# A change to a kernel

A Trainium2 kernel in raw Bass. Each change is traced through the code before it is run; then its result is given, and at the end why.

## The inputs

From the reference program:

~~~python
kernel_name = 'mk_perceiver_d1_seqx_r4_8b0b00'
~~~

The reference program's inputs, by name, type and shape:

~~~text
x: float32 [128, 32, 256]
ctx_1024: float32 [128, 257, 256]
mask_BxSxS2_ff0: float32 [128, 32, 257]
L0_xattn_Wq: float32 [256, 256]
L0_xattn_bq: float32 [256]
L0_xattn_Wk: float32 [256, 256]
L0_xattn_bk: float32 [256]
L0_xattn_Wv: float32 [256, 256]
L0_xattn_bv: float32 [256]
L0_xattn_Wo: float32 [256, 256]
L0_xattn_bo: float32 [256]
L0_attn_W_in: float32 [784, 256]
L0_attn_conv_w: float32 [768, 4]
L0_attn_conv_b: float32 [768]
L0_attn_A_param: float32 [16]
L0_attn_dt_bias: float32 [16]
L0_attn_W_out: float32 [256, 256]
L0_ffn_w_router: float32 [8, 256]
L0_ffn_w_gate: float32 [8, 256, 704]
L0_ffn_w_up: float32 [8, 256, 704]
L0_ffn_w_down: float32 [8, 704, 256]
~~~

## The kernel

This version passes the check below. Parts that the changes do not touch are left out, as marked.

~~~python
import concourse.bass as bass
from concourse import mybir
from contextlib import ExitStack
F32 = mybir.dt.float32
F32R = mybir.dt.float32r
I32 = mybir.dt.int32
U32 = mybir.dt.uint32
ALU = mybir.AluOpType
ACT = mybir.ActivationFunctionType
AX = mybir.AxisListType
P = 128
B, Q, S, D = 128, 32, 257, 256
H, HD = 16, 16
E, F, TOPK = 8, 704, 2
NH = D // P
SP = S + 1
TB = P // Q
# ... lines 18 to 20 left out
NG = H // HG
GW = HG * HD
TC = 2
LAST = TC * P
KC = 4
NC = 3 * D // P
# ... lines 27 to 32 left out
assert NSLOT % 2 == 1
# ... lines 34 to 38 left out
PARAMS = dict(wq=NH * D, wk=NH * D, wv=NH * D, wo=NH * D, wdt=NH * H, wout=NH * D,
              wrt=NH * E, bq=NH, bk=NH, bv=NH, bo=D, convw=NC * KC, convb=NC, apar=H, dtb=H)
CONSTS = dict(ident=P, sel=Q, hm=HG, dm=HG, er=D, ep=D, trib=P, tris=P, ones=P, gt=Q, le=Q,
              bm8=P // HD, iota8=E, tok=2 * TOPK, nhalf=1, eps=1)
# ... lines 43 to 50 left out
def held(eng, met, *waits):
    for _, value in waits:
        if not isinstance(value, int):
# ... lines 54 to 57 left out
def at_least(eng, sem, value):
    if not isinstance(value, int) or value > 0:
        eng.wait_ge(sem, value)
def perceiver(nc, xd, ctxd, ctxl, maskd, pard, wxbcd, cond, padd, wgd, wud, wdd, outd):
# ... lines 62 to 66 left out
    with keep:
# ... lines 68 to 73 left out
        assert TCOL * 4 <= 3 * NH * D
# ... lines 75 to 79 left out
        def cst(name):
            a, b = CCOL[name]
            return con[:, a:b]
        attend(nc, xd, ctxd, ctxl, maskd, pard, wxbcd, cond, padd, wgd, wud, wdd, d_high, d_low, zbuf, table, outd, con, cst, wg, wu, wd,
               par, tab, info, tab_in, info_done, w_in, wd_in)
        spare = [par[:, TCOL * 4:], con[:, CCOL["er"][0]:CCOL["tris"][1]]]
        experts(nc, zbuf, outd, cst, spare, wg, wu, wd, d_low, tab, info, tab_in, info_done, w_in, wd_in)
def runs(i):
    return not isinstance(i, int) or 0 <= i < NT
def attend(nc, xd, ctxd, ctxl, maskd, pard, wxbcd, cond, padd, wgd, wud, wdd, d_high, d_low, zbuf, table, outd, con, cst, wg, wu, wd,
           par, tab, info, tab_in, info_done, w_in, wd_in):
    own = ExitStack()
    with own:
# ... lines 93 to 103 left out
        def prm(name):
            a, b = PCOL[name]
            return par[:, a:b]
        def halves(name):
            return prm(name).rearrange("p (a n) -> p a n", a=NH)
        wq, wk, wv, wo = (halves(n) for n in ("wq", "wk", "wv", "wo"))
        wdt, wout, wrt = (halves(n) for n in ("wdt", "wout", "wrt"))
        ident, ones = cst("ident"), cst("ones")
        room = wd[:, :, :, :].rearrange("p e c d -> p (e c d)").bitcast(F32)
        used = [0]
        def part(n):
            used[0] += n
            assert used[0] <= E * FC * D
            return room[:, used[0] - n:used[0]]
        ctx = part(TB * NH * SP).rearrange("p (b c t) -> p b c t", b=TB, c=NH)
# ... lines 119 to 122 left out
        msk = part(TB * S).rearrange("p (b t) -> p b t", b=TB)
# ... lines 124 to 149 left out
        dtv = sb("dtv", [P, 11, H])
# ... lines 151 to 154 left out
        sv = sb("sv", [P, 8, TOPK])
        ri = sb("ri", [P, 3, TOPK], I32)
        pay = sb("pay", [P, TOPK, 4], I32)
        tokf = sb("tokf", [P, 2 * TOPK])
        spare = wg[:, :, :, :].rearrange("p e c n -> p (e c n)")
        cut = [0]
        def carve(n):
            cut[0] += n
            assert cut[0] <= E * NH * F
            return spare[:, cut[0] - n:cut[0]]
        wxbc = carve(NH * 3 * D).rearrange("p (a n) -> p a n", a=NH)
        ctl = carve(NH * B).rearrange("p (a n) -> p a n", a=NH)
        xp = carve(NC * (Q + KC - 1)).rearrange("p (c l) -> p c l", c=NC)
        cv = carve(2 * NC * Q).rearrange("p (k c l) -> p k c l", k=2, c=NC)
# ... lines 169 to 175 stand in the diff
        SC = [ps(f"sc{r}") for r in range(NG)]
        PT = ps("pt")
        M = ps("m")
        OT = K[:, 0:NH * 2 * Q].rearrange("p (a h q) -> p a h q", a=NH, h=2)
        RP = K[0:2 * H, NH * 2 * Q:NH * 2 * Q + Q]
        M2 = M[:, 0:NH * P].rearrange("p (a n) -> p a n", a=NH)
        M2K = M[:, NH * P:2 * NH * P].rearrange("p (a n) -> p a n", a=NH)
        RK = M[:, 2 * H:2 * H + E]
        raw_in, raw_high, raw_low, raw_out = sem("raw_in"), sem("raw_high"), sem("raw_low"), sem("raw_out")
        par_in, con_in, ctl_in, pad_in = sem("par_in"), sem("con_in"), sem("ctl_in"), sem("pad_in")
        wxbc_in = sem("wxbc_in")
        hi_done, lo_done, wh_done, wl_done = sem("hi_done"), sem("lo_done"), sem("wh_done"), sem("wl_done")
        ctx_in = [sem(f"ctx_in{b}") for b in range(TB)]
        msk_in = [sem(f"msk_in{b}") for b in range(TB)]
# ... lines 190 to 194 left out
        pt_ready, pt_done = sem("pt_ready"), sem("pt_done")
# ... lines 196 to 205 left out
        dt_ready, dt_done, nabs_done, u_done, soft, a_done = (sem("dt_ready"), sem("dt_done"), sem("nabs_done"),
                                                              sem("u_done"), sem("soft"), sem("a_done"))
        cum_ready, ep_done, en_done, c2_ready = sem("cum_ready"), sem("ep_done"), sem("en_done"), sem("c2_ready")
        norm_done, rn_done, yn_done = sem("norm_done"), sem("rn_done"), sem("yn_done")
        ynT_ready, ynT_done, y_ready, x2_done = sem("ynT_ready"), sem("ynT_done"), sem("y_ready"), sem("x2_done")
        st3, mv3, var3, rstd3, z3_done = sem("st3"), sem("mv3"), sem("var3"), sem("rstd3"), sem("z3_done")
        z3T_ready, z3T_done, lg_ready, lg_done = sem("z3T_ready"), sem("z3T_done"), sem("lg_ready"), sem("lg_done")
        top_done, index_done, expert_done, oh_done, mm_done, diff_done, gate_e = (
            sem("top_done"), sem("index_done"), sem("expert_done"), sem("oh_done"), sem("mm_done"), sem("diff_done"),
            sem("gate_e"))
        ranked, rank_done, gate_sum, whole, col_done, row_a, row_b = (
            sem("ranked"), sem("rank_done"), sem("gate_sum"), sem("whole"), sem("col_done"), sem("row_a"), sem("row_b"))
        pay_done, chosen_done = sem("pay_done"), sem("chosen_done")
# ... lines 219 to 224 stand in the diff
        def steps(eng, tile):
            for i in range(4):
                tile(i)
            with eng.Fori(4, NT - 3) as i:
                tile(i)
            for i in range(NT - 3, NT + 3):
                tile(i)
        def with_pieces(eng, tile):
            for i in range(4):
                tile(i)
            tile(4, 0)
            with eng.Fori(5, 4 + PIECES) as i:
                tile(i, i - 4)
            for i in range(4 + PIECES, NT + 3):
                tile(i)
        def following(i, b, by=1):
            return i + (b + by) // TB, (b + by) % TB
        @block.sync
        def _(sp):
            def load_ctx(i, b):
                if not (isinstance(i, int) and i == 0):
                    sp.wait_ge(lo_done, 4 * i + b - 3)
                sp.dma_start(ctx[:, b:b + 1], ctxd[:, bass.ds(4 * i + b, 1), :, :]).then_inc(ctx_in[b], 16)
            def load_mask(i, b):
                if not (isinstance(i, int) and i == 0):
# ... lines 250 to 254 left out
            def load_x(i):
                if not (isinstance(i, int) and i == 0):
                    sp.wait_ge(z1_done, i)
                sp.dma_start(xt[:, :], xd[bass.ds(P * i, P), :]).then_inc(xt_in, 16)
            def load_residual(j):
                if not (isinstance(j, int) and j == 0):
# ... lines 261 to 273 left out
            for b in range(1, TB):
# ... lines 275 to 293 left out
            def tile(i, k=None):
                if k is not None:
                    load_piece(k)
                for b in range(TB):
                    if runs(i + 1):
                        load_ctx(i + 1, b)
                        load_mask(i + 1, b)
                    if b == 2 and runs(i) and not (isinstance(i, int) and i == 0):
                        load_residual(i)
                    if b == 3 and runs(i - 2):
                        store_z3(i - 2)
                    if b == 3 and runs(i + 3):
                        load_x(i + 3)
# ... lines 307 to 313 stand in the diff
            tile(4, 0)
            load_expert(1)
            with sp.Fori(5, 3 + E) as i:
                tile(i, i - 4)
                load_expert(i - 3)
            with sp.Fori(3 + E, 4 + PIECES) as i:
                tile(i, i - 4)
            for i in range(4 + PIECES, NT):
                tile(i)
            sp.wait_ge(o_ready, B)
            sp.wait_ge(px_done, 2 * B)
            sp.wait_ge(raw_out, 32 * PIECES)
            for e in range(E):
# ... lines 327 to 335 left out
        def _(pe):
            def mm(out, lhsT, rhs, start=True, stop=True):
                return nc.tensor.matmul(out, lhsT, rhs, start=start, stop=stop)
            def last_values():
# ... lines 340 to 342 left out
                for a in range(NH):
                    for c in range(NH):
                        mm(M2[:, a, :], wv[:, c, a * P:(a + 1) * P], ctl[:, c, :], c == 0, c == NH - 1)
                    for c in range(NH):
                        last = mm(M2K[:, a, :], wk[:, c, a * P:(a + 1) * P], ctl[:, c, :], c == 0, c == NH - 1)
                last.then_inc(vl_ready, 1)
            def project_k(i, b):
# ... lines 350 to 352 left out
                if isinstance(n, int) and n < 3:
# ... lines 354 to 356 left out
                for a in range(NH):
                    for c in range(NH):
                        for k, (w, x) in enumerate(((wkh, hi), (wkh, lo), (wkl, hi))):
                            last = mm(K2[:, a, :], w[:, c, a * P:(a + 1) * P], x[:, c, 0:LAST],
                                      c == 0 and k == 0, c == NH - 1 and k == 2)
                last.then_inc(k_ready, 1)
            def project_v(i, b):
                n = 4 * i + b
                hi, lo = ctx_hi[:, b % 2], ctx_lo[:, b % 2]
                if isinstance(n, int) and n < 2:
                    at_least(pe, v_done, n)
                else:
                    pe.wait_ge(pt_done, 2 * n - 2)
                for t in range(TC):
                    for c in range(NH):
                        for k, (x, w) in enumerate(((hi, wvh), (hi, wvl), (lo, wvh))):
                            last = mm(V_[:, t * D:(t + 1) * D], x[:, c, t * P:(t + 1) * P], w[:, c, :],
                                      c == 0 and k == 0, c == NH - 1 and k == 2)
                last.then_inc(v_ready, 1)
            def scores(i, b):
# ... lines 377 to 379 left out
                if b == 1 and runs(i - 2):
                    pe.wait_ge(a_done, i - 1)
                for r in range(NG):
                    rows = slice(r * Q, (r + 1) * Q)
                    for a in range(NH):
                        last = mm(SC[r][a * 2 * Q:(a + 1) * 2 * Q, 0:S], qbd[rows, b % 2, a, :], kT[rows, b % 2, a, 0:S])
                    last.then_inc(s_ready, 1)
            def transpose_probs(i, b, d):
# ... lines 388 to 391 left out
                for g in (2 * d, 2 * d + 1):
                    for t in range(TC):
                        o = ((g % 2) * TC + t) * P
                        last = nc.tensor.transpose((PT, V_)[d][:, o:o + P], pr[:, g, t * P:(t + 1) * P], ident)
                last.then_inc(pt_ready, 1)
            def weigh_values(i, b):
                n = 4 * i + b
                pe.wait_ge(pt_done, 2 * n + 2)
# ... lines 400 to 403 left out
                for a in range(NH):
                    for t in range(TC):
                        for r in range(NG):
                            mm(OT[r * Q:(r + 1) * Q, a, :, :], v[:, b % 2, t, a * P + r * Q:a * P + (r + 1) * Q],
                               pT[:, r, t, a * 2 * Q:(a + 1) * 2 * Q], t == 0, t == TC - 1)
                pe.wait_ge(px_done, 2 * n + 2)
                mm(RP, px[:, b % 2].rearrange("p k a g h -> p (k a g h)"), cst("sel")).then_inc(o_ready, 1)
# ... lines 411 to 417 left out
            def queries(i):
                pe.wait_ge(z1T_done, i + 1)
                for a in range(NH):
                    for c in range(NH):
                        last = mm(M2[:, a, :], wq[:, c, a * P:(a + 1) * P], z1T[:, c, :], c == 0, c == NH - 1)
                last.then_inc(q_ready, 1)
            def expand(j):
                pe.wait_ge(rp_done, 4 * (j + 1))
                for k, e in enumerate(("er", "ep")):
                    for a in range(NH):
                        o = (k * NH + a) * P
                        last = mm(M[:, o:o + P], cst(e)[:, a * P:(a + 1) * P], rp[:, :])
                last.then_inc(ex_ready, 1)
            def project_out(j):
                pe.wait_ge(aT_done, NH * (j + 1))
                for a in range(NH):
                    last = mm(M[:, 0:D], aT[:, a, :], wo[:, a, :], a == 0, a == NH - 1)
# ... lines 435 to 438 left out
            def project_dt(j):
                pe.wait_ge(z2T_done, j + 1)
                for a in range(NH):
                    last = mm(M[:, 0:H], z2T[:, a, :], wdt[:, a, :], a == 0, a == NH - 1)
                last.then_inc(dt_ready, 1)
            def sum_a(j):
                pe.wait_ge(a_done, j + 1)
                mm(M[:, 0:H], cst("trib"), dtv[:, 5, :]).then_inc(cum_ready, 1)
            def sum_decay_and_rank(j, k):
                if runs(j):
                    pe.wait_ge(en_done, j + 1)
                    last = mm(M[:, 0:H], cst("trib"), dtv[:, 7, :])
                if runs(k):
                    pe.wait_ge(mm_done, k + 1)
                    pe.wait_ge(chosen_done, k + 1)
                    mm(RK, cst("tris"), lg[:, 2, :], True, False)
                    last = mm(RK, ones, chosen[:, :], False, True)
                last.then_inc(c2_ready, 1)
            def turn_y(j):
                pe.wait_ge(yn_done, j + 1)
                transpose2(yn, ynT_ready)
            def project_y(j):
                pe.wait_ge(ynT_done, j + 1)
                for a in range(NH):
                    last = mm(M[:, 0:D], ynT[:, a, :], wout[:, a, :], a == 0, a == NH - 1)
                last.then_inc(y_ready, 1)
            def turn_z3(j):
                pe.wait_ge(z3_done, j + 1)
                transpose2(z3, z3T_ready)
            def router(j):
                pe.wait_ge(z3T_done, j + 1)
# ... lines 470 to 503 stand in the diff
                        pe.wait_ge(en_done, i - 1)
                    if isinstance(i, int) and i == 1:
                        pe.wait_ge(z1T_done, 3)
                    expand(i - 1)
                if b == 1 and runs(i - 2):
                    if runs(i - 1):
                        pe.wait_ge(x1_done, i)
                    else:
                        pe.wait_ge(chosen_done, i - 1)
                    turn_y(i - 2)
                if b == 2 and runs(i + 1):
                    if runs(i - 1):
                        pe.wait_ge(z2T_done, i)
                    queries(i + 1)
                if b == 3 and runs(i - 2):
                    router(i - 2)
            def turn_b(i, b):
                if b == 0 and (runs(i - 2) or runs(i - 3)):
                    if runs(i - 1):
# ... lines 523 to 529 stand in the diff
                    if runs(i + 1):
                        pe.wait_ge(qs_done, NH * (i + 2))
                    project_dt(i - 1)
                if b == 3 and runs(i + 2):
# ... lines 534 to 540 stand in the diff
            def turn_c(i, b):
                if b == 0 and runs(i - 1):
                    if runs(i - 2):
                        pe.wait_ge(norm_done, i - 1)
                    if runs(i - 3):
                        pe.wait_ge(chosen_done, i - 1)
                    project_out(i - 1)
                if b == 1 and runs(i - 1):
                    if runs(i - 2):
                        pe.wait_ge(x2_done, i - 1)
                    turn_z2(i - 1)
                if b == 2 and runs(i - 2):
# ... lines 553 to 564 stand in the diff
                    turn_c(*((i, b - 1) if b else (i - 1, TB - 1)))
                    if runs(two[0]):
                        project_k(*two)
                        project_v(*two)
                    turn_a(i, b)
                    if runs(i):
                        weigh_values(i, b)
                    if runs(nxt[0]):
                        transpose_probs(*nxt, 0)
                    turn_b(i, b)
                    if runs(nxt[0]):
                        transpose_probs(*nxt, 1)
                    if runs(two[0]):
                        scores(*two)
# ... lines 579 to 596 left out
            mm(M[:, 0:E], ones, chosen[:, :]).then_inc(cnt_ready, 1)
            pe.wait_ge(plan, PLAN)
            for k in range(2):
                last = mm(M[0:1, (k + 1) * P:(k + 2) * P], tl[:, 3 + k:4 + k], ident)
            last.then_inc(plan_ready, 1)
        @block.scalar
        def _(act):
            def copy(out, in_, **kw):
                return nc.scalar.activation(out, in_, ACT.Copy, **kw)
            def split_high(i, b):
# ... lines 607 to 609 left out
                copy(ctx_hi[:, b % 2].rearrange("p c t -> p (c t)"), ctx[:, b].rearrange("p c t -> p (c t)")
                     ).then_inc(hi_done, 1)
            def take_values(i, b):
# ... lines 613 to 615 left out
                copy(v[:, b % 2, :, :].rearrange("p t d -> p (t d)"), V_[:, :]).then_inc(v_done, 1)
            def exponentials(i, b, *groups):
                n = 4 * i + b
                for g in groups:
# ... lines 620 to 624 left out
                    nc.scalar.activation(pr[:, g, :], sm[:, g, :], ACT.Exp, bias=nmx[:, g:g + 1], scale=-1.0,
                                         accum_out=rsum[:, g:g + 1]).then_inc(exp_done, 1)
            def take_probs(i, b, d):
# ... lines 628 to 631 left out
                copy(pT[:, 2 * d:2 * d + 2, :, :].rearrange("p g t n -> p (g t n)"), (PT, V_)[d][:, :]).then_inc(pt_done, 1)
            def take_rp(i, b):
# ... lines 634 to 638 left out
                copy(rp[0:2 * H, b * Q:(b + 1) * Q], RP).then_inc(rp_done, 1)
            def take2(dst, ready, done, j):
                act.wait_ge(ready, j + 1)
                copy(dst[:, :, :], M2).then_inc(done, 1)
            def take_z1T(i):
                take2(z1T, z1T_ready, z1T_done, i)
            def keep(j):
                act.wait_ge(x1_done, j + 1)
                at_least(act, x2_done, j)
                copy(xk[:, :], x1[:, :]).then_inc(kept, 1)
            def decays(j):
                act.wait_ge(cum_ready, j + 1)
                at_least(act, rn_done, j)
                nc.scalar.activation(dtv[:, 6, :], M[:, 0:H], ACT.Exp).then_inc(ep_done, 1)
                nc.scalar.activation(dtv[:, 7, :], M[:, 0:H], ACT.Exp, scale=-1.0).then_inc(en_done, 1)
            def soft_exp(j):
                act.wait_ge(nabs_done, j + 1)
                nc.scalar.activation(dtv[:, 2, :], dtv[:, 1, :], ACT.Exp).then_inc(u_done, 1)
# ... lines 657 to 667 stand in the diff
                copy(y0[:, :], M[:, 0:D]).then_inc(ssd_act, 1)
            def take_z2T(j):
                take2(z2T, z2T_ready, z2T_done, j)
            def take_ynT(j):
                take2(ynT, ynT_ready, ynT_done, j)
            def take_z3T(j):
                take2(z3T, z3T_ready, z3T_done, j)
            def piece_high(k):
                act.wait_ge(raw_in, 16 * (k + 1))
                at_least(act, raw_out, 32 * k)
                copy(raw_hi.bitcast(F32R), raw).then_inc(raw_high, 1)
            def tile(i, k=None):
                for b in range(TB):
                    nxt, two, three = following(i, b), following(i, b, 2), following(i, b, 3)
                    if runs(three[0]):
                        split_high(*three)
                    if b == 2 and runs(i - 1):
                        keep(i - 1)
                    if runs(nxt[0]):
# ... lines 687 to 692 stand in the diff
                        take_z3T(i - 2)
                    if runs(nxt[0]):
# ... lines 695 to 702 stand in the diff
                        take_ynT(i - 2)
                    if runs(two[0]):
                        take_values(*two)
                    if runs(nxt[0]):
                        take_probs(*nxt, 0)
                    if b == 3 and runs(i + 2):
                        take_z1T(i + 2)
                    if b != 0 and runs(i):
                        take_rp(i, b)
                    if runs(nxt[0]):
# ... lines 713 to 718 stand in the diff
            copy(wkh[:, :, :], wk).then_inc(wh_done, 1)
            copy(wvh[:, :, :], wv).then_inc(wh_done, 1)
            split_high(0, 0)
            take_z1T(0)
            split_high(0, 1)
            take_values(0, 0)
            split_high(0, 2)
            exponentials(0, 0, 0, 1, 2, 3)
            take_values(0, 1)
            take_probs(0, 0, 0)
            take_probs(0, 0, 1)
            take_z1T(1)
            with_pieces(act, tile)
        @block.vector
        def _(dve):
            V = nc.vector
            def take_keys(i, b, *chunks):
# ... lines 736 to 738 left out
                for a in chunks:
                    V.tensor_scalar(kT[:, b % 2, a, 0:LAST], K2[:, a, :], prm("bk")[:, a:a + 1], None, ALU.add
                                    ).then_inc(k_done, 1)
            def maxima(i, b, *groups):
                n = 4 * i + b
                for g in groups:
# ... lines 745 to 748 left out
                    V.tensor_tensor_reduce(sm[:, g, :], SC[g][:, 0:S], msk[:, b, :], -1.0, 3.0e38, ALU.add, ALU.min,
# ... lines 750 to 758 left out
            def first_head(i, b):
# ... lines 760 to 762 left out
                V.tensor_scalar(om[:, :, :], OT[:, :, 0, :], own2[:, 0:1], None, ALU.mult).then_inc(om_done, 1)
            def second_head(i, b):
                n = 4 * i + b
                dve.wait_ge(om_done, n + 1)
                V.scalar_tensor_tensor(ou[:, :, b * Q:(b + 1) * Q], OT[:, :, 1, :], own2[:, 1:2], om[:, :, :],
                                       ALU.mult, ALU.add).then_inc(ou_done, 1)
# ... lines 769 to 775 left out
            def take_queries(i):
                dve.wait_ge(q_ready, i + 1)
                at_least(dve, qbd_done, 4 * i)
                for a in range(NH):
                    V.tensor_scalar(qs[:, a, :], M2[:, a, :], prm("bq")[:, a:a + 1], float(HD) ** -0.5,
                                    ALU.add, ALU.mult).then_inc(qs_done, 1)
            def weigh(j):
                dve.wait_ge(ex_ready, j + 1)
                dve.wait_ge(ou_done, 4 * (j + 1))
                EX = M[:, :].rearrange("p (k a n) -> p k a n", k=2, a=NH)
                V.tensor_tensor(t1[:, :, :], EX[:, 0], ou[:, :, :], ALU.mult).then_inc(t_done, 1)
                V.tensor_tensor(t2[:, :, :].rearrange("p a (b q) -> p a b q", b=TB),
                                EX[:, 1].rearrange("p a (b q) -> p a b q", b=TB),
                                vl[:, :, bass.ds(TB * j, TB)].unsqueeze(3).broadcast_to([P, NH, TB, Q]),
                                ALU.mult).then_inc(t_done, 1)
            def attention_out(j):
                dve.wait_ge(t_done, 2 * (j + 1))
                at_least(dve, wo_ready, j)
                for a in range(NH):
                    V.scalar_tensor_tensor(aT[:, a, :], t1[:, a, :], prm("bv")[:, a:a + 1], t2[:, a, :],
                                           ALU.add, ALU.add).then_inc(aT_done, 1)
            def residual1(j):
# ... lines 798 to 801 left out
                V.tensor_tensor(x1[:, :], M[:, 0:D], xr[:, :], ALU.add).then_inc(x1_done, 1)
# ... lines 803 to 805 left out
            def soft_in(j):
                dve.wait_ge(dt_ready, j + 1)
                V.tensor_tensor(dtv[:, 0, :], M[:, 0:H], prm("dtb"), ALU.add).then_inc(dt_done, 1)
                dve.wait_ge(dt_done, j + 1)
                V.tensor_scalar(dtv[:, 10, :], dtv[:, 0, :], 0.0, None, ALU.max).then_inc(soft_max, 1)
                V.scalar_tensor_tensor(dtv[:, 1, :], dtv[:, 0, :], -1.0, dtv[:, 0, :], ALU.mult, ALU.min
                                       ).then_inc(nabs_done, 1)
            su, sy, sw = dtv[:, 2, :], dtv[:, 4, :], dtv[:, 3, :]
            sr, sp_y, sp_sum, ss = (SC[1][:, SP + k * H:SP + (k + 1) * H] for k in range(4))
            def softplus_add(j):
                dve.wait_ge(u_done, j + 1)
                dve.wait_ge(soft_max, j + 1)
                V.tensor_scalar(sr, su, 2.0, None, ALU.add).then_inc(soft, 1)
# ... lines 819 to 821 left out
            def softplus_ratio(j):
                dve.wait_ge(soft, NSOFT * j + 2)
                V.tensor_tensor(sy, su, ss, ALU.mult).then_inc(soft, 1)
                V.tensor_tensor(sp_y, su, ss, ALU.mult).then_inc(soft, 1)
            def softplus_square(j):
                dve.wait_ge(soft, NSOFT * j + 4)
                V.tensor_tensor(sw, sp_y, sy, ALU.mult).then_inc(soft, 1)
            def softplus_series(j, first, last):
                if first == 0:
                    dve.wait_ge(soft, NSOFT * j + 5)
                    V.tensor_scalar(ss, sw, 1.0 / ATANH[0], None, ALU.mult).then_inc(soft, 1)
                for k in range(max(first, 1), last):
                    dve.wait_ge(soft, NSOFT * j + 5 + k)
                    V.scalar_tensor_tensor(ss, ss, 1.0 / ATANH[k], sw, ALU.add, ALU.mult).then_inc(soft, 1)
            def softplus_log(j):
                dve.wait_ge(soft, NSOFT * j + NSOFT - 1)
                V.scalar_tensor_tensor(ss, ss, 1.0, sy, ALU.add, ALU.mult).then_inc(soft, 1)
            def softplus_sum(j):
                dve.wait_ge(soft, NSOFT * j + NSOFT)
                V.scalar_tensor_tensor(sp_sum, ss, 2.0, dtv[:, 10, :], ALU.mult, ALU.add).then_inc(soft_sum, 1)
            def softplus_end(j):
                dve.wait_ge(soft_sum, j + 1)
                at_least(dve, cum_ready, j)
                V.tensor_tensor(dtv[:, 5, :], sp_sum, prm("apar"), ALU.mult).then_inc(a_done, 1)
            def norms(j):
                dve.wait_ge(c2_ready, j + 1)
                dve.wait_ge(ep_done, j + 1)
                V.tensor_tensor(dtv[:, 8, :], M[:, 0:H], dtv[:, 6, :], ALU.mult).then_inc(norm_done, 1)
                dve.wait_ge(norm_done, j + 1)
                V.reciprocal(dtv[:, 9, :], dtv[:, 8, :]).then_inc(rn_done, 1)
            def scale_y(j):
                dve.wait_ge(rn_done, j + 1)
                at_least(dve, ynT_ready, j)
                V.tensor_tensor(yn[:, :].rearrange("p (h d) -> p h d", h=H), y0[:, :].rearrange("p (h d) -> p h d", h=H),
                                dtv[:, 9, :].unsqueeze(2).broadcast_to([P, H, HD]), ALU.mult).then_inc(yn_done, 1)
            def residual2(j):
# ... lines 858 to 861 left out
                V.tensor_tensor(x2[:, :], M[:, 0:D], xk[:, :], ALU.add).then_inc(x2_done, 1)
                held(dve, (init, 2), (x2_done, j + 1))
                statistics(x2[:, :], 2, j, st3, mv3, z3_done)
            def normalise3(j):
# ... lines 866 to 868 left out
                V.tensor_scalar(z3[:, :], x2[:, :], mv[:, 2, 0:1], rs[:, 2, 1:2], ALU.subtract, ALU.mult
                                ).then_inc(z3_done, 1)
            def normalise2(j):
                dve.wait_ge(rstd2, j + 1)
                at_least(dve, z2T_ready, j)
                V.tensor_scalar(z2[:, :], x1[:, :], mv[:, 1, 0:1], rs[:, 1, 1:2], ALU.subtract, ALU.mult
                                ).then_inc(z2_done, 1)
            def take_logits(j):
                dve.wait_ge(lg_ready, j + 1)
                V.tensor_copy(lg[:, 0, :], M[:, 0:E]).then_inc(lg_done, 1)
# ... lines 879 to 888 left out
            def select_one_hot(j):
                dve.wait_ge(expert_done, j + 1)
                V.tensor_tensor(oh[:, :, :], cst("iota8").unsqueeze(1).broadcast_to([P, TOPK, E]),
                                sv[:, 2, :].unsqueeze(2).broadcast_to([P, TOPK, E]), ALU.is_equal).then_inc(oh_done, 1)
            def select_both(j):
                dve.wait_ge(oh_done, j + 1)
                at_least(dve, chosen_done, j + 1)
                V.tensor_tensor(lg[:, 2, :], oh[:, 0, :], oh[:, 1, :], ALU.add).then_inc(mm_done, 1)
            def take_ranks(j):
                dve.wait_ge(c2_ready, j + 2)
                V.tensor_tensor(ohr[:, :, :], oh[:, :, :], RK.unsqueeze(1).broadcast_to([P, TOPK, E]), ALU.mult
                                ).then_inc(ranked, 1)
                V.tensor_tensor(chosen[:, :], chosen[:, :], lg[:, 2, :], ALU.add).then_inc(chosen_done, 1)
            def place(j):
                gate = pay[:, :, 2:3].bitcast(F32).rearrange("p k c -> p (k c)")
                dve.wait_ge(ranked, j + 1)
                V.tensor_reduce(sv[:, 3, :], ohr[:, :, :], AX.X, ALU.add).then_inc(rank_done, 1)
                dve.wait_ge(gate_e, j + 1)
                V.tensor_scalar(sv[:, 4, 0:1], sv[:, 1, 0:1], 1.0, None, ALU.add).then_inc(gate_sum, 1)
                dve.wait_ge(rank_done, j + 1)
                V.tensor_copy(ri[:, 0, :], sv[:, 3, :]).then_inc(whole, 1)
                V.tensor_scalar(sv[:, 5, :], sv[:, 3, :], float(TCOL), None, ALU.mult).then_inc(row_a, 1)
# ... lines 911 to 918 left out
                V.scalar_tensor_tensor(sv[:, 6, :], sv[:, 2, :], float(TPE), sv[:, 5, :], ALU.mult, ALU.add
# ... lines 920 to 922 left out
                V.tensor_tensor(gate[:, 1:2], gate[:, 0:1], sv[:, 1, 0:1], ALU.mult).then_inc(pay_done, 1)
                V.tensor_scalar(tokf[:, :], tokf[:, :], float(P), None, ALU.add).then_inc(pay_done, 1)
                dve.wait_ge(col_done, j + 1)
                dve.wait_ge(row_b, j + 1)
                V.scalar_tensor_tensor(ri[:, 2, :], ri[:, 1, :], 1.0 - P * TCOL, sv[:, 6, :], ALU.mult, ALU.add
                                       ).then_inc(pay_done, 1)
            def plan_tiles():
                k = [0]
                def link(ins):
                    k[0] += 1
                    ins.then_inc(plan, 1)
                    if k[0] < PLAN:
                        dve.wait_ge(plan, k[0])
                number = cst("tok")[:, 0:1]
                dve.wait_ge(cnt_ready, 1)
                link(V.tensor_scalar(cnti[:, :], M[:, 0:E], float(P - 1), None, ALU.add))
                link(V.tensor_scalar(cnti[:, :], cnti[:, :], P.bit_length() - 1, None, ALU.logical_shift_right))
                link(V.tensor_copy(cnt[:, 0, :], cnti[:, :]))
                link(V.tensor_tensor_scan(cnt[:, 1, :], ones[:, 0:E], cnt[:, 0, :], 0.0, ALU.mult, ALU.add))
                link(V.tensor_scalar(past[:, 0, :], cnt[:, 1, :], number, None, ALU.is_le))
                link(V.tensor_tensor(past[:, 1, :], past[:, 0, :], cnt[:, 0, :], ALU.mult))
                link(V.tensor_reduce(tl[:, 0:2], past[:, :, :], AX.X, ALU.add))
                link(V.tensor_tensor(tl[:, 2:3], number, tl[:, 1:2], ALU.subtract))
                link(V.scalar_tensor_tensor(tl[:, 3:4], tl[:, 0:1], float(TPE), tl[:, 2:3], ALU.mult, ALU.add))
                link(V.tensor_scalar(tl[:, 4:5], tl[:, 0:1], float(E - 1), None, ALU.min))
# ... lines 948 to 985 stand in the diff
                    soft_now = b == 3 and runs(i - 1)
                    pick_now = b == 3 and runs(i - 2)
                    if runs(nxt[0]):
                        maxima(*nxt, 0, 1)
                    if soft_now:
                        softplus_add(i - 1)
                    if runs(nxt[0]):
                        maxima(*nxt, 2)
                    if soft_now:
                        softplus_inverse(i - 1)
                    if runs(nxt[0]):
                        maxima(*nxt, 3)
                    if soft_now:
# ... lines 999 to 1036 left out
                    if runs(i):
                        first_head(i, b)
                    if pick_now:
                        select_index(i - 2)
                    if runs(i):
                        second_head(i, b)
                    if soft_now:
                        softplus_end(i - 1)
                    if pick_now:
                        select_number(i - 2)
                        select_one_hot(i - 2)
                        select_both(i - 2)
                    if b == 0 and runs(i - 2):
                        norms(i - 2)
# ... lines 1051 to 1063 stand in the diff
            dve.wait_ge(con_in, 16)
            V.tensor_tensor(own2[:, :], cst("hm")[:, 0:2], cst("hm")[:, 2:4], ALU.add).then_inc(own_done, 1)
            V.tensor_copy(tokf[:, :], cst("tok")).then_inc(init, 1)
            dve.wait_ge(init, 2)
            statistics1(0)
            for k, (w, h, l) in enumerate(((wk, wkh, wkl), (wv, wvh, wvl))):
                dve.wait_ge(wh_done, k + 1)
                V.tensor_tensor(l[:, :, :], w, h[:, :, :].bitcast(F32), ALU.subtract).then_inc(wl_done, 1)
            dve.wait_ge(vl_ready, 1)
            V.tensor_copy(vl[:, :, :], M2).then_inc(vl_done, 1)
            for a in range(NH):
                V.tensor_scalar(kl[:, a, :], M2K[:, a, :], prm("bk")[:, a:a + 1], None, ALU.add).then_inc(vl_done, 1)
            take_queries(0)
            statistics1(1)
# ... lines 1078 to 1085 left out
        def _(pool):
            G = nc.gpsimd
            def power(k, j, s_mv, s_var, s_rstd):
                pool.wait_ge(s_mv, j + 1)
                G.tensor_tensor(rs[:, k, 0:1], mv[:, k, 1:2], cst("eps"), ALU.add).then_inc(s_var, 1)
                pool.wait_ge(s_var, j + 1)
                G.tensor_tensor(rs[:, k, 1:2], rs[:, k, 0:1], cst("nhalf"), ALU.pow).then_inc(s_rstd, 1)
            def normalise(k, src, dst, j, s_mv, s_var, s_rstd, s_turned, s_done):
                power(k, j, s_mv, s_var, s_rstd)
                held(pool, (con_in, 16), (s_rstd, j + 1), (s_turned, j))
                G.tensor_scalar(dst[:, :], src[:, :], mv[:, k, 0:1], rs[:, k, 1:2], ALU.subtract, ALU.mult
# ... lines 1097 to 1104 left out
            def lay_queries(i, b):
# ... lines 1106 to 1108 left out
                G.tensor_tensor(qbd[:, b % 2].rearrange("p a (h q) -> p a h q", h=2),
                                qs[:, :, b * Q:(b + 1) * Q].unsqueeze(2).broadcast_to([P, NH, 2, Q]),
                                own2[:, :].unsqueeze(1).unsqueeze(3).broadcast_to([P, NH, 2, Q]), ALU.mult
                                ).then_inc(qbd_done, 1)
                G.tensor_copy(kT[:, b % 2, :, LAST:SP], kl[:, :, bass.ds(n, 1)].broadcast_to([P, NH, SP - LAST])
                              ).then_inc(last_done, 1)
            def last_probs(i, b):
                n = 4 * i + b
                pool.wait_ge(rec_done, n + 1)
                G.tensor_tensor(rr[:, 1, :], pr[:, :, LAST], rr[:, 0, :], ALU.mult).then_inc(pl_done, 1)
                pool.wait_ge(pl_done, n + 1)
                at_least(pool, o_ready, n - 1)
                for k in range(2):
                    G.tensor_tensor(px[:, b % 2, k].rearrange("p a g h -> p g a h"),
                                    rr[:, k, :].unsqueeze(2).unsqueeze(3).broadcast_to([P, NG, NH, 2]),
                                    cst("dm").rearrange("p (a h) -> p a h", a=NH).unsqueeze(1)
                                    .broadcast_to([P, NG, NH, 2]), ALU.mult).then_inc(px_done, 1)
            def add_bias(j):
                pool.wait_ge(xr_in, 16 * (j + 1))
                G.tensor_tensor(xr[:, :], xr[:, :], prm("bo"), ALU.add).then_inc(xb_done, 1)
# ... lines 1129 to 1137 left out
            def tile(i, k=None):
                for b in range(TB):
# ... lines 1140 to 1175 left out
def experts(nc, zbuf, outd, cst, spare, wg, wu, wd, d_low, tab, info, tab_in, info_done, w_in, wd_in):
    own = ExitStack()
    with own:
# ... lines 1179 to 1182 left out
        ident = cst("ident")
# ... lines 1184 to 1188 left out
        assert spare[1].shape[1] >= FC * P
# ... lines 1190 to 1227 left out
        def turn(t, s):
            return t // 2 if isinstance(t, int) else (t - s) // 2
        @block.sync
        def _(sp):
            def load_low(t, s):
                e = nc.sync.value_load(expert_of(t), min_val=0, max_val=E - 1)
                at_least(sp, y_ready, t - 1)
                sp.dma_start(dl[:, s].rearrange("p c n -> p (c n)").bitcast(F32).unsqueeze(1),
# ... lines 1236 to 1244 left out
        def _(pe):
            def mm(out, lhsT, rhs, start=True, stop=True):
                return nc.tensor.matmul(out, lhsT, rhs, start=start, stop=stop)
            def turn_z(t, s):
                pe.wait_ge(zg_in[s], 16 * (t // 2 + 1) if isinstance(t, int) else 16 * ((t - s) // 2 + 1))
# ... lines 1250 to 1253 left out
            def product(out, x, w, first, last):
                (xh, xl), (wh, wl) = x, w
                for k, (a, b) in enumerate(((xh, wh), (xh, wl), (xl, wh))):
                    ins = mm(out, a, b, first and k == 0, last and k == 2)
                return ins
# ... lines 1259 to 1357 left out
        def _(dve):
# ... lines 1359 to 1372 left out
            def gate_up(t):
# ... lines 1374 to 1376 left out
                V.tensor_tensor(hb[:, 0:F].rearrange("p (f n) -> p f n", f=2), sg[:, :, :], UB[:, :, 0:FH], ALU.mult
# ... lines 1378 to 1399 left out
        def _(pool):
            G = nc.gpsimd
            def owners(dst, t, done):
                col = G.value_load(info[0:1, 0, bass.ds(t, 1)], min_val=0, max_val=TCOL - 1)
                G.tensor_copy(dst.unsqueeze(1), tab[:, bass.ds(col, 1), :]).then_inc(done, 1)
# ... lines 1405 to 1410 left out
            def scatter(t, s):
                held(pool, (tab_in, 16), (oi_done, t + 1), (y_done, t + 1), (y_out, 16 * t))
                G.indirect_dma_start(outd[:, :], bass.IndirectOffsetOnAxis(oi[:, s, 1:2].bitcast(U32), 0),
                                     yb[:, s, :], None, compute_op=ALU.add).then_inc(y_out, 16)
# ... lines 1415 to 1436 left out
def kernel(**inputs):
# ... lines 1438 to 1443 left out
    def wide(x):
        return np.broadcast_to(x.reshape(1, -1), (P, x.size))
    w_in = a["L0_attn_W_in"].T
    packed = dict(wq=rows(a["L0_xattn_Wq"].T), wk=rows(a["L0_xattn_Wk"].T), wv=rows(a["L0_xattn_Wv"].T),
# ... lines 1448 to 1451 left out
                  convb=a["L0_attn_conv_b"].reshape(NC, P).T, apar=wide(a["L0_attn_A_param"]),
# ... lines 1453 to 1457 left out
    const = dict(ident=p == m, sel=p % Q == q, hm=p // HD % HG == np.arange(HG),
                 bm=p // HD == np.arange(2 * HG), dm=p // Q == np.arange(HG), er=ch // HD == p,
                 ep=ch // HD == p - H, trib=(p // Q == m // Q) & (p <= m), tris=p < m, ones=p + m >= 0,
                 gt=p > q, le=p <= q, bm8=p // HD == np.arange(P // HD), iota8=p * 0 + np.arange(E),
# ... lines 1462 to 1484 left out
~~~

## The check

Each version is built for the chip and then run in the instruction-level simulator with its race detector on. The run must end, and the outputs must be finite and agree with the reference within bounds. A version can fail by a data race, a semaphore race, a deadlock, NaN or inf, wrong values, a read of memory that it has not written, or a refusal by the build. The simulator fills memory that was never written with NaN and refuses most reads of bytes that still belong to an earlier tile. The race detector takes semaphore waits and drains, with what follows from them, as order. Queue order serves between TensorE's matmuls and transposes, except in the row-tile case below; on another engine it does not order a compute instruction's write after an earlier compute instruction's read, whatever the distance. It also counts as data races, when nothing orders them, two engines on one PSUM bank and 32-partition quadrant, reads included; two matmuls from different row tiles of one tiling mode into one bank and quadrant; and two Pool instructions in which different Q7 cores both read or both write the same 16 partitions, the cores being counted from each operand's start partition. A wait on an engine's compute instruction covers its earlier compute instructions. Most reads of SBUF or PSUM bytes last written under another tensor's name are refused, padding included.

## Change 1, to the kernel above

~~~diff
--- before.py
+++ after.py
@@ -169,7 +169,6 @@
         cT = carve(NC * Q).rearrange("p (c l) -> p c l", c=NC)
         cbd = carve(NH * 8 * Q).rearrange("p (a h l) -> p a h l", a=NH, h=8)
         gs, at_, ls, ws = (carve(H * Q)[0:Q].rearrange("p (h l) -> p h l", h=H) for _ in range(4))
-        w4 = carve(H * P)[0:Q].rearrange("p (h b l) -> p h b l", h=H, b=TB)
         xs = carve(D)[0:Q]
         K, V_ = ps("k"), ps("v_p")
         K2 = K[:, 0:NH * LAST].rearrange("p (a t) -> p a t", a=NH)
@@ -219,6 +218,7 @@
         ssd_pe, ssd_act, ssd_dve = sem("ssd_pe"), sem("ssd_act"), sem("ssd_dve")
         init, soft_sum, soft_max = sem("init"), sem("soft_sum"), sem("soft_max")
         NSOFT = len(ATANH) + 6
+        SSD_X, SSD_A, SSD_C = 2, 3, 12
         PLAN = 10
         cnt_ready, plan, plan_ready = sem("cnt_ready"), sem("plan"), sem("plan_ready")
         block = own.enter_context(nc.Block(no_gpsimd_drain=True))
@@ -307,7 +307,7 @@
                 if k is not None:
                     store_piece(k)
             tile(0), tile(1), tile(2)
-            sp.wait_ge(ssd_act, 4)
+            sp.wait_ge(ssd_act, 3)
             sp.wait_ge(vl_done, 3)
             tile(3)
             load_expert(0)
@@ -470,34 +470,36 @@
                 for a in range(NH):
                     last = mm(M[:, 0:E], z3T[:, a, :], wrt[:, a, :], a == 0, a == NH - 1)
                 last.then_inc(lg_ready, 1)
-            def ssd():
+            def ssd_project():
                 pe.wait_ge(wxbc_in, 16)
-                pe.wait_ge(a_done, 1)
-                pe.wait_ge(norm_done, 1)
+                pe.wait_ge(dt_done, 1)
                 for c in range(NC):
                     for a in range(NH):
                         last = mm(M[:, c * Q:(c + 1) * Q], wxbc[:, a, c * P:(c + 1) * P], z2T[:, a, 0:Q],
                                   a == 0, a == NH - 1)
                 last.then_inc(ssd_pe, 1)
-                pe.wait_ge(ssd_dve, 11)
+            def ssd_sums(n):
+                pe.wait_ge(pt_done, 2 * n - 1)
+                pe.wait_ge(ssd_dve, SSD_A)
+                mm(PT[0:Q, :], cst("gt")[0:Q, :], at_[:, :, :].rearrange("p h l -> p (h l)")).then_inc(ssd_pe, 1)
+            def ssd_mix():
+                pe.wait_ge(norm_done, 1)
+                pe.wait_ge(ssd_dve, SSD_C)
                 for a in range(NH):
                     last = mm(M[0:Q, a * 8 * Q:(a + 1) * 8 * Q], cT[:, 2 + a, :],
                               cbd[:, a, :, :].rearrange("p h l -> p (h l)"))
                 last.then_inc(ssd_pe, 1)
-                pe.wait_ge(ssd_act, 1)
-                pe.wait_ge(ssd_dve, 12)
-                mm(M[0:Q, :], cst("gt")[0:Q, :], at_[:, :, :].rearrange("p h l -> p (h l)")).then_inc(ssd_pe, 1)
-                pe.wait_ge(ssd_act, 2)
+                pe.wait_ge(ssd_dve, SSD_C + 1)
                 for a in range(NH):
                     last = nc.tensor.transpose(M[0:Q, a * P:(a + 1) * P], cT[:, 4 + a, :], ident)
                 last.then_inc(ssd_pe, 1)
+                pe.wait_ge(ssd_act, 2)
+                pe.wait_ge(ssd_dve, SSD_C + 2)
+                for h in range(H):
+                    for b in range(TB):
+                        last = mm(M[b * Q:(b + 1) * Q, h * HD:(h + 1) * HD], ws[:, h, :], xs[:, h * HD:(h + 1) * HD])
+                last.then_inc(ssd_pe, 1)
                 pe.wait_ge(ssd_act, 3)
-                pe.wait_ge(ssd_dve, 14)
-                for h in range(H):
-                    last = mm(M[:, h * HD:(h + 1) * HD], w4[:, h, :, :].rearrange("p b l -> p (b l)"),
-                              xs[:, h * HD:(h + 1) * HD])
-                last.then_inc(ssd_pe, 1)
-                pe.wait_ge(ssd_act, 4)
             def turn_a(i, b):
                 if b == 0 and runs(i - 1):
                     if runs(i - 2):
@@ -523,7 +525,7 @@
                         pe.wait_ge(t_done, 2 * i)
                     sum_decay_and_rank(i - 2, i - 3)
                     if isinstance(i, int) and i == 2:
-                        ssd()
+                        ssd_mix()
                 if b == 1 and runs(i - 2):
                     project_y(i - 2)
                 if b == 2 and runs(i - 1):
@@ -534,7 +536,7 @@
                     if runs(i - 2):
                         pe.wait_ge(lg_done, i - 1)
                     elif runs(i - 1):
-                        pe.wait_ge(dt_done, i)
+                        pe.wait_ge(ssd_dve, SSD_X)
                     else:
                         pe.wait_ge(qs_done, NH * (i + 2))
                     turn_z1(i + 2)
@@ -553,12 +555,16 @@
                     if runs(i - 1):
                         pe.wait_ge(dt_done, i)
                     turn_z3(i - 2)
+                if b == 2 and isinstance(i, int) and i == 1:
+                    ssd_project()
                 if b == 3 and runs(i - 1):
                     if runs(i + 2):
                         pe.wait_ge(z1T_done, i + 3)
                     elif runs(i - 2):
                         pe.wait_ge(lg_done, i - 1)
                     sum_a(i - 1)
+                    if isinstance(i, int) and i == 1:
+                        ssd_sums(TB * (i + 1) + 1)
             def tile(i):
                 for b in range(TB):
                     nxt, two = following(i, b), following(i, b, 2)
@@ -657,11 +663,10 @@
             def gate_exp(j):
                 act.wait_ge(diff_done, j + 1)
                 nc.scalar.activation(sv[:, 1, 0:1], sv[:, 0, 0:1], ACT.Exp).then_inc(gate_e, 1)
-            def ssd():
+            def ssd_exp():
                 act.wait_ge(ssd_pe, 2)
-                copy(gs[:, :, :].rearrange("p h l -> p (h l)"), M[0:Q, :]).then_inc(ssd_act, 1)
-                act.wait_ge(ssd_pe, 3)
-                nc.scalar.activation(ls[:, :, :].rearrange("p h l -> p (h l)"), M[0:Q, :], ACT.Exp).then_inc(ssd_act, 1)
+                nc.scalar.activation(ls[:, :, :].rearrange("p h l -> p (h l)"), PT[0:Q, :], ACT.Exp).then_inc(ssd_act, 1)
+            def ssd_out():
                 act.wait_ge(ssd_pe, 4)
                 copy(xs, M[0:Q, 0:D]).then_inc(ssd_act, 1)
                 act.wait_ge(ssd_pe, 5)
@@ -687,6 +692,8 @@
                         exponentials(*nxt, 0)
                     if b == 0 and runs(i - 2):
                         decays(i - 2)
+                    if b == 0 and isinstance(i, int) and i == 2:
+                        ssd_exp()
                     if b == 2 and runs(i - 1):
                         take_z2T(i - 1)
                     if b == 3 and runs(i - 2):
@@ -695,8 +702,6 @@
                         exponentials(*nxt, 1, 2, 3)
                     if b == 0 and runs(i - 3):
                         gate_exp(i - 3)
-                    if b == 0 and isinstance(i, int) and i == 2:
-                        ssd()
                     if b == 1 and k is not None:
                         piece_high(k)
                     if b == 1 and runs(i - 2):
@@ -713,6 +718,8 @@
                         take_probs(*nxt, 1)
                     if b == 0 and runs(i):
                         take_rp(i, b)
+                    if b == 0 and isinstance(i, int) and i == 2:
+                        ssd_out()
                     if b == 2 and runs(i - 1):
                         soft_exp(i - 1)
             act.wait_ge(par_in, 16)
@@ -948,38 +955,41 @@
                 dve.wait_ge(plan_ready, 1)
                 V.tensor_copy(info[0:1, :, :], M[0:1, P:3 * P].rearrange("p (k n) -> p k n", k=2)[:, :, 0:NSLOT + 1]
                               ).then_inc(info_done, 1)
-            def ssd():
-                k = [0]
-                def link(ins):
-                    k[0] += 1
-                    ins.then_inc(ssd_dve, 1)
-                    dve.wait_ge(ssd_dve, k[0])
+            ssd_steps = [0]
+            def ssd_step(ins):
+                ssd_steps[0] += 1
+                ins.then_inc(ssd_dve, 1)
+                dve.wait_ge(ssd_dve, ssd_steps[0])
+            def ssd_conv():
+                le = cst("le")[0:Q, :].unsqueeze(1).broadcast_to([Q, H, Q])
                 dve.wait_ge(ssd_pe, 1)
-                link(V.memset(xp[:, :, 0:KC - 1], 0.0))
-                link(V.tensor_copy(xp[:, :, KC - 1:], M[:, 0:NC * Q].rearrange("p (c l) -> p c l", c=NC)))
+                ssd_step(V.memset(xp[:, :, 0:KC - 1], 0.0))
+                ssd_step(V.tensor_copy(xp[:, :, KC - 1:], M[:, 0:NC * Q].rearrange("p (c l) -> p c l", c=NC)))
+                assert ssd_steps[0] == SSD_X
+                dve.wait_ge(a_done, 1)
+                ssd_step(V.tensor_tensor(at_, dtv[0:Q, 5, :].unsqueeze(2).broadcast_to([Q, H, Q]), le, ALU.mult))
+                assert ssd_steps[0] == SSD_A
                 taps = prm("convw").rearrange("p (c k) -> p c k", k=KC)
                 def tap(n):
                     return taps[:, :, n:n + 1].broadcast_to([P, NC, Q])
-                link(V.tensor_tensor(cv[:, 0], xp[:, :, 0:Q], tap(0), ALU.mult))
+                ssd_step(V.tensor_tensor(cv[:, 0], xp[:, :, 0:Q], tap(0), ALU.mult))
                 for n in range(1, KC):
-                    link(V.tensor_tensor(cv[:, 1], xp[:, :, n:n + Q], tap(n), ALU.mult))
-                    link(V.tensor_tensor(cv[:, 0], cv[:, 0], cv[:, 1], ALU.add))
-                link(V.tensor_tensor(cT, cv[:, 0], prm("convb").unsqueeze(2).broadcast_to([P, NC, Q]), ALU.add))
+                    ssd_step(V.tensor_tensor(cv[:, 1], xp[:, :, n:n + Q], tap(n), ALU.mult))
+                    ssd_step(V.tensor_tensor(cv[:, 0], cv[:, 0], cv[:, 1], ALU.add))
+                ssd_step(V.tensor_tensor(cT, cv[:, 0], prm("convb").unsqueeze(2).broadcast_to([P, NC, Q]), ALU.add))
                 n8 = P // HD
                 for a in range(NH):
                     last = V.tensor_tensor(cbd[:, a], cT[:, a, :].unsqueeze(1).broadcast_to([P, n8, Q]),
                                            cst("bm8").unsqueeze(2).broadcast_to([P, n8, Q]), ALU.mult)
-                link(last)
+                ssd_step(last)
+                assert ssd_steps[0] == SSD_C
+            def ssd_weights():
                 le = cst("le")[0:Q, :].unsqueeze(1).broadcast_to([Q, H, Q])
-                link(V.tensor_tensor(at_, dtv[0:Q, 5, :].unsqueeze(2).broadcast_to([Q, H, Q]), le, ALU.mult))
-                dve.wait_ge(ssd_act, 2)
-                link(V.tensor_tensor(ws, gs, ls, ALU.mult))
-                for h in range(H):
-                    last = V.tensor_tensor(w4[:, h], ws[:, h, :].unsqueeze(1).broadcast_to([Q, TB, Q]),
-                                           cst("le")[0:Q, :].unsqueeze(1).broadcast_to([Q, TB, Q]), ALU.mult)
-                link(last)
-                assert k[0] == 14, k[0]
-                dve.wait_ge(ssd_act, 4)
+                dve.wait_ge(ssd_pe, 3)
+                ssd_step(V.tensor_tensor(gs, M[0:Q, :].rearrange("p (h l) -> p h l", h=H), le, ALU.mult))
+                dve.wait_ge(ssd_act, 1)
+                ssd_step(V.tensor_tensor(ws, gs, ls, ALU.mult))
+                dve.wait_ge(ssd_act, 3)
             def tile(i):
                 for b in range(TB):
                     nxt, two = following(i, b), following(i, b, 2)
@@ -1051,13 +1061,15 @@
                     if b == 0 and runs(i - 3):
                         take_ranks(i - 3)
                     if b == 0 and isinstance(i, int) and i == 2:
-                        ssd()
+                        ssd_weights()
                     if b == 0 and runs(i - 2):
                         scale_y(i - 2)
                     if b == 1 and runs(i - 2):
                         residual2(i - 2)
                     if b == 2 and runs(i - 1):
                         soft_in(i - 1)
+                    if b == 3 and isinstance(i, int) and i == 1:
+                        ssd_conv()
             V.memset(chosen[:, :], 0.0).then_inc(chosen_done, 1)
             V.memset(rp[:, :], 0.0).then_inc(blank_rows, 1)
             V.memset(pay[:, :, :].rearrange("p k c -> p (k c)"), 0).then_inc(init, 1)
~~~

### Trace

1. The diff, hunk by hunk.
   - Carving: `w4` goes, so only `xs` moves inside the `wg` room.
   - Constants `SSD_X, SSD_A, SSD_C = 2, 3, 12` appear.
   - Sync: the wait before `tile(3)` drops from `ssd_act` 4 to 3.
   - TensorE: `ssd` splits into `ssd_project` (bank M, 192 columns), `ssd_sums` (bank PT, rows 0:32) and `ssd_mix` (bank M; the last products become 32-row outputs per `b`).
   - `turn_b`: at b == 0, i == 2 calls `ssd_mix`; at b == 3 the wait `dt_done` becomes `ssd_dve` >= 2.
   - `turn_c`: `ssd_project` at (1,2), `ssd_sums(9)` at (1,3).
   - ScalarE: `ssd_exp` reads PT, `ssd_out` writes `xs` and `y0`. `ssd_exp` follows `decays` and `ssd_out` follows `take_rp`, both in (2,0).
   - VectorE: `ssd_conv` ends (1,3); `ssd_weights` sits in (2,0) after `norms`.

2. Step counts on `ssd_dve`. The memset is 1 and the copy out of M is 2, matching SSD_X. `at_` is 3, matching SSD_A. Tap 0 is 4, three pairs reach 10, `cT` is 11 and `cbd` is 12, matching SSD_C. `gs` is 13 and `ws` is 14, so TensorE's waits for 13 and 14 name the right steps. The asserts hold.

3. `ssd_project` runs in `turn_c(1,2)`, which TensorE reaches at the start of (1,3). It waits `dt_done` 1, so VectorE's read of M[:, 0:H] is over. `z2T` was already awaited by `project_dt(0)` in `turn_b(1,2)`. Could `turn_z1(3)` overwrite the 192 columns too early? It waits `ssd_dve` >= 2, the copy of M into `xp`. That closes it.

4. Can that wait close a cycle? TensorE in (1,3) has already issued `project_k(2,1)`, `project_v(2,1)`, `weigh_values(1,3)` and `transpose_probs(2,0,0)`. VectorE in (1,3) needs scores(2,0), issued in (1,2), and `o_ready` from `weigh_values(1,3)`. `softplus_add(0)` needs `u_done` from ScalarE's (1,2). ScalarE's `take_z1T(3)` waits for TensorE, but its (2,0) exponentials and its `take_probs(2,0,0)` come before it. No cycle is visible on the printed lines; parts of VectorE's tile are left out.

5. `ssd_sums(9)` waits `pt_done` >= 17. Context 8 brings `pt_done` to 17 with its d = 0 copy out of PT, so PT is free. `ssd_dve` 3 covers `at_`, and VectorE reaches it at the end of (1,3) after `a_done` 1 from `softplus_end(0)`. Who keeps the d = 0 transpose of context 9 from overwriting PT before `ssd_exp` has read it? That transpose reads `pr` for group 1, whose Exp is issued after `ssd_exp` on ScalarE (`exponentials(*nxt, 1, 2, 3)`). The transposes' own wait is in left-out lines, but a wait on that Exp covers the earlier read. The Trainium skill's PSUM page asks for guarding by bank and quadrant; a wait of that kind gives it.

6. Values. `at_` is masked by `le`, so the sums for l <= m are 0 and Exp gives 1. `gs` is now masked by `le`, so `ws = gs * ls` carries the mask that `w4` used to add. Each of the four outputs M[b*32:(b+1)*32, h*16:...] gets the same product `ws[:, h, :]` by `xs`, as the replicated `w4` gave. The operands start at partition 0, so the row tile is the same throughout and only the column tile changes. The groups are single matmuls over disjoint columns, so cleared written-bits cost nothing.

7. Now the order in (2,0) on TensorE. The tile body reads:
   - `turn_c(1,3)`, `project_k(2,2)`, `project_v(2,2)`, `turn_a(2,0)`, `weigh_values(2,0)`
   - `transpose_probs(*nxt, 0)` with nxt = (2,1), n = 9
   - `turn_b(i, b)`
   - `transpose_probs(*nxt, 1)`, then `scores(*two)`.

   `turn_b(2,0)` runs `sum_decay_and_rank(0, -1)` and then `ssd_mix()`. Inside `ssd_mix`: wait `norm_done` 1 and `ssd_dve` 12, product into M, `ssd_pe` 3; wait `ssd_dve` 13, transposes, `ssd_pe` 4; then `pe.wait_ge(ssd_act, 2)`.

8. Who raises `ssd_act` to 2? `ssd_exp` gives 1. The next increment is `copy(xs, M[0:Q, 0:D]).then_inc(ssd_act, 1)` in `ssd_out`; the third is the `y0` copy. No other instruction increments it on the printed lines.

9. Where is `ssd_out` on ScalarE? In (2,0) the order is `split_high(2,3)`, `exponentials(2,1,0)`, `decays(0)`, `ssd_exp`, `exponentials(2,1; 1,2,3)`, `take_values(2,2)`, `take_probs(*nxt, 0)`, `take_probs(*nxt, 1)`, `take_rp(2,0)`, `ssd_out`. So `take_probs(2,1,1)` stands in front of it. That copy reads `(PT, V_)[1]`, bank V_, which `transpose_probs(2,1,1)` fills with `then_inc(pt_ready, 1)`. Its wait is in left-out lines 628 to 631, but the copy consumes exactly that transpose, whose two-per-context count is `pt_ready` 2*9 + 2 = 20.

10. Can `pt_ready` reach 20 while TensorE stands in `ssd_mix`? Contexts 0 to 8 give 18, and `transpose_probs(2,1,0)`, issued before `turn_b`, gives 19. The twentieth comes from `transpose_probs(*nxt, 1)`, which is after `turn_b` in TensorE's stream. TensorE is stopped at `ssd_act` >= 2, and ScalarE is stopped at `pt_ready` 20. The Trainium skill (PSUM page) describes ScalarE's queue as strict FIFO, so `ssd_out` cannot pass the copy; a TensorE wait likewise holds the transposes behind it. The cycle is closed. In the earlier version ScalarE's `ssd()` ran before both `take_probs` calls, so this wait could be met.

11. The rest follows: VectorE stops in `ssd_weights` at `dve.wait_ge(ssd_act, 3)`, and Sync stops before `tile(3)` at `ssd_act` >= 3. Neither supplies the missing increment. `ssd_weights` itself does reach 14, since `ssd_act` 1 comes from `ssd_exp`, ahead of the blocked copy.

12. Weighing. Counts, masking, PT reuse and the early projection into M hold as far as printed. The cycle between `pe.wait_ge(ssd_act, 2)` and `take_probs(2,1,1)` lies on every schedule, because both engines issue in fixed order. No race or unwritten read before it was found. The forecast is a hang in tile 2, b = 0.

Verdict before the run: it deadlocks (chance of passing: 3 in 100).

### Result

The version deadlocked.

~~~text
DeadlockException: Deadlock detected!
simulate(): machine quiescent with 8 timeline(s) still parked — deadlock:
  Core 0: ACT waits for PE, PE waits for ACT.
  The program has branches, so an instruction said to be still to come may never run.
  Core 0: ACT is stuck at I-3749 (Activation, kernel.py:611): pt_ready (Sem141) is 19 and must be >= 20. PE I-1520 (Matmult, kernel.py:395) would add 1, but comes 69 instructions after I-1449, where PE is stuck; 44 more instructions would add to it.
  Core 0: PE is stuck at I-1449 (EventSemaphore, just before kernel.py:338): ssd_act (Sem220) is 1 and must be >= 2. ACT I-3755 (Activation, kernel.py:611) would add 1, but comes 3 instructions after I-3749, where ACT is stuck; 1 more instruction would add to it.
  Core 0: DVE is stuck at I-5231 (EventSemaphore, just before kernel.py:862): ssd_act (Sem220) is 1 and must be >= 3. ACT I-3755 (Activation, kernel.py:611) would add 1, but comes 3 instructions after I-3749, where ACT is stuck; 1 more instruction would add to it.
  Core 0: SP is stuck at I-163 (DMACopy, kernel.py:252): max_done (Sem139) is 40 and must be >= 44. DVE I-10073 (ISA, kernel.py:756) would add 1, but comes 5 instructions after I-5231, where DVE is stuck; 87 more instructions would add to it.
  Core 0: PL is stuck at I-7137 (TensorTensor, kernel.py:1115): hi_done (Sem113) is 12 and must be >= 13. ACT I-3760 (Activation, kernel.py:611) would add 1, but comes 6 instructions after I-3749, where ACT is stuck; 27 more instructions would add to i
~~~

## Trying a fix

Step 10 found it: ACT needs `pt_ready` 20 (it is 19) in `take_probs(2,1,1)`; PE needs `ssd_act` 2 (it is 1) inside `ssd_mix`. The fault is the placing of `ssd_out`; DVE, SP and PL only follow. The last line is cut.

~~~diff
--- before.py
+++ after.py
@@ -715,10 +715,10 @@
                     if b != 0 and runs(i):
                         take_rp(i, b)
+                    if b == 0 and isinstance(i, int) and i == 2:
+                        ssd_out()
                     if runs(nxt[0]):
                         take_probs(*nxt, 1)
                     if b == 0 and runs(i):
                         take_rp(i, b)
-                    if b == 0 and isinstance(i, int) and i == 2:
-                        ssd_out()
                     if b == 2 and runs(i - 1):
                         soft_exp(i - 1)
~~~

`ssd_out` now stands after `take_probs(2,1,0)`, whose transposes precede `ssd_mix`, and before the copy that needs the later ones. Its waits for `ssd_pe` 4 and 5 rest on `ssd_weights`, which the run shows DVE passing as far as `ssd_act` 3. All counts stay. What remains is a race or wrong value behind the hang, in PT or in the 32-row products; the printed waits seem to cover both. Chance of passing: 85 in 100.

The patched version passed the check.

The run confirms that moving `ssd_out()` cures the fault, and no second one showed; the patched version was not run on a chip. No wait, count or instruction is altered. Given up is only the change's place for those two copies: `take_probs(2,1,1)` and `take_rp(2,0)` now queue behind them. The try says that the printed waits seem to cover PT; that goes too far, since the wait in `transpose_probs` that keeps context 9 out of PT until `ssd_exp` has read it stands in left-out lines.

## Why change 1 failed

The rule that decides is issue order: an engine's wait holds back everything later in its own stream, and the Trainium skill's PSUM page gives ScalarE's queue as strict FIFO. Before the change, `ssd()` on ScalarE stood ahead of both `take_probs` calls, so its copies needed nothing that TensorE issues after `turn_b`. These are real semaphore waits that nothing can meet, so a chip should hang as well (not run).

The trace in hindsight. Steps 7 to 10 decided it. Step 11 is false in one clause: "Sync stops before `tile(3)` at `ssd_act` >= 3". The message has SP at a DMACopy waiting for `max_done`, which VectorE supplies; that wait is not among the printed lines. The main finding does not depend on it.

Step 9 inferred ScalarE's `pt_ready` wait from left-out lines, and the message confirms it. Step 5 closed the reuse of PT on a left-out wait. The patched version keeps these lines and passed the race detector.

To carry over. When one engine's handshake is split and its parts move to new places among existing calls, place each wait and its increment in both engines' issue orders, and check that nothing ahead of the increment waits, directly or through a third engine, for work behind the other engine's wait.
